# A change to a kernel

A Trainium2 kernel in raw Bass. Each change is traced through the code before it is run; then its result is given, and at the end why.

## The inputs

From the reference program:

~~~python
kernel_name = 'mk_lm_tower_d1_tok_ids768_r4_3e7bb3'
~~~

The reference program's inputs, by name, type and shape:

~~~text
x: int32 [64, 128]
fside_BSS_adj_cooc: float32 [64, 128, 128]
itok_BS_1_30519: int32 [64, 128]
fside_BSS_adj_het: float32 [64, 128, 128]
itok_BS_0_30521: int32 [64, 128]
fside_BSS_adj_isg: float32 [64, 128, 128]
itok_BS_1_30520: int32 [64, 128]
L0_tok_word_emb: float32 [30522, 192]
L0_tok_pos_emb: float32 [128, 192]
L0_tok_W_cooc: float32 [16, 192]
L0_tok_b_cooc: float32 [16]
L0_tok_W_het: float32 [16, 192]
L0_tok_b_het: float32 [16]
L0_tok_W_isg: float32 [16, 192]
L0_tok_b_isg: float32 [16]
L0_tok_W_proj: float32 [192, 240]
L0_tok_b_proj: float32 [192]
L0_tok_ln_gamma: float32 [192]
L0_tok_ln_beta: float32 [192]
L0_attn_w1: float32 [16, 3]
L0_attn_b1: float32 [16]
L0_attn_w2: float32 [16, 16]
L0_attn_b2: float32 [16]
L0_attn_w3: float32 [192, 16]
L0_attn_b3: float32 [192]
L0_attn_freq: float32 [16]
L0_attn_deltas_abs: float32 [192]
L0_attn_bias: float32 [192]
L0_ffn_Wr: float32 [8, 192]
L0_ffn_Wi: float32 [8, 768, 192]
L0_ffn_bi: float32 [8, 768]
L0_ffn_Wo: float32 [8, 192, 768]
L0_ffn_bo: float32 [8, 192]
~~~

## The kernel

This version passes the check below. Parts that the changes do not touch are left out, as marked.

~~~python
from contextlib import ExitStack
import concourse.bass as bass
from concourse import mybir
B, S, D = 64, 128, 192
V = 30522
GRAPHS, GD = 3, 16
E, F = 8, 768
D0 = 128
D1 = D - D0
PG = D1 + GRAPHS * GD
Q = 4
NQ = B // Q
# ... lines 13 to 18 left out
TS = 256
NT = (2 * B * S + E * (TS - 1)) // TS
NC = NT * TS // 128
CC = 8
# ... lines 23 to 28 stand in the diff
W3 = 3
WB = 2
ROUNDS = -(-NT // WB)
# ... lines 32 to 37 left out
NFFT = 2 * S
EPS_TOK, EPS_LN = 1e-12, 1e-5
# ... lines 40 to 43 left out
MAGIC = 12582912.0
SPARE = TS
def tower(nc, t, out):
# ... lines 47 to 49 left out
    with ctx:
        def sb(name, shape, dt=fp32):
            return ctx.enter_context(nc.sbuf_tensor(name, shape, dt))
        def sem(name):
            return ctx.enter_context(nc.semaphore(name))
        def repeat(ap, at, n):
            dims = [list(d) for d in ap.ap]
            dims.insert(at, [0, n])
            return bass.AP(tensor=ap.tensor, offset=ap.offset, ap=dims)
# ... lines 59 to 63 left out
        def after(eng, semaphore, value):
            if not isinstance(value, int) or value > 0:
                eng.wait_ge(semaphore, value)
        def steps(eng, n, body, first=1, last=0):
            for it in range(first):
                body(it)
            with eng.Fori(first, n - last) as it:
                body(it)
            for it in range(n - last, n):
                body(it)
# ... lines 74 to 81 left out
        ident = sb("ident", [128, 128])
# ... lines 83 to 85 left out
        zero_f = sb("zero_f", [128, 2, D])
        iota_f = sb("iota_f", [128, 256])
# ... lines 88 to 95 stand in the diff
        posb = sb("posb", [128, D])
        scale_shift = sb("scale_shift", [128, 2 * D])
        gamma, beta = scale_shift[:, 0:D], scale_shift[:, D:2 * D]
        wg = sb("wg", [128, 2, GRAPHS, 128])
        gbias = sb("gbias", [128, 1])
# ... lines 101 to 103 left out
        filt = sb("filt", [128, 2, 4])
        net = sb("net", [16, 16 + D + 3 + 16 + S])
        w2T, w3T, net_cols = net[:, 0:16], net[:, 16:16 + D], net[:, 16 + D:19 + D]
        w1T, net_z = net[0:3, 19 + D:35 + D], net[0:3, 35 + D:35 + D + S]
        kT = sb("kT", [128, 2, NFFT])
        emb_g = sb("emb_g", [128, 2, Q, D])
        ev_g = sb("ev_g", [128, 2, GRAPHS, Q, D])
        adj_s = sb("adj_s", [128, 2, GRAPHS, Q, 128])
        gt_s = sb("gt_s", [128, 2, KG])
        xt0 = sb("xt0", [128, 2, Q * 128])
        xt1 = sb("xt1", [128, 2, Q * 128])
        ys = sb("ys", [128, 2, Q, D])
        start = ys[:, :, :, :].rearrange("p a b d -> p (a b d)")
        pos, bproj = start[:, 0:D], start[:, D:2 * D]
        posT0, posT1 = start[:, 2 * D:2 * D + 128], start[0:D1, 2 * D + 128:2 * D + 256]
        dec = start[:, 2 * D + 256:2 * D + 512].rearrange("p (c t) -> p c t", c=2)
        sinb = start[0:16, 2 * D + 512:2 * D + 1152].rearrange("p (n t) -> p n t", n=5)
# ... lines 121 to 133 stand in the diff
        xrow = U_room[:, 0:B * XROW // 2].bitcast(bf16).rearrange("p (b x) -> p b x", b=B)
        old_adj = adj_s[:, :, :, :, :].rearrange("p a j q h -> p (a j q h)")
# ... lines 136 to 191 left out
        bank = [ctx.enter_context(nc.psum_tensor(f"bank{i}", [128, 512], fp32)) for i in range(8)]
        loaded = sem("loaded")
        ids_in = sem("ids_in")
        cast_done = sem("cast_done")
        filt_step = sem("filt_step")
        filt_in = sem("filt_in")
        filt_arg = sem("filt_arg")
        kpad_stored = sem("kpad_stored")
        kready = sem("kready")
        dec_done = sem("dec_done")
        pos_done = sem("pos_done")
# ... lines 203 to 214 stand in the diff
        gt_ready = sem("gt_ready")
        gfeat = sem("gfeat")
        gfeat_ready = sem("gfeat_ready")
        proj = sem("proj")
        proj_read = sem("proj_read")
        ln_ready = sem("ln_ready")
        rows_done = sem("rows_done")
# ... lines 222 to 225 left out
        w_out = sem("w_out")
# ... lines 227 to 260 left out
        biased = sem("biased")
        yo_ready = sem("yo_ready")
# ... lines 263 to 268 stand in the diff
        @block.sync
        def _(sp):
            n = [0]
            def load(dst, src):
                n[0] += 1
                sp.dma_start(dst, src).then_inc(loaded, 16)
            sp.dma_start(ids_i[:, :, :], t["ids"].rearrange("p (j b) -> p j b", j=1 + GRAPHS)).then_inc(ids_in, 16)
# ... lines 276 to 295 left out
            def load_adj(i, p):
                for j in range(GRAPHS):
                    sp.dma_start(adj_s[:, p, j, :, :].rearrange("p r h -> p (r h)"),
                                 t["adj"][j][bass.ds(i * Q, Q), :, :].rearrange("b (c r) h -> (b c) (r h)", r=Q)).then_inc(adj_in[p], 16)
            def load_expert(e):
                sp.dma_start(wst[:, :], t["wsrc"][bass.ds(e, 1), :, :].rearrange("e p x -> p (e x)")).then_inc(w_in, 16)
                bi, bo = parts(blob)[2], parts(blob)[5]
# ... lines 303 to 318 stand in the diff
            sp.wait_ge(kpad_stored, 32)
# ... lines 320 to 326 stand in the diff
            with sp.Fori(1, NCH // RING) as it:
                for s in range(RING):
                    sp.wait_ge(turned, it * RING + s + 1 - RING)
                    load_toep(it * RING + s, s)
            def store_rows(g):
                sp.dma_start(out_rows[bass.ds(g * GRP, GRP), :, :].rearrange("b s d -> s b d"),
                             Hs[:, bass.ds(g * GRP, GRP), :]).then_inc(h_out, 16)
                sp.wait_ge(wts_done, g + 1)
                sp.sem_inc(sp_turn, 1)
                sp.wait_ge(lo_done, QG * (g + 1))
                sp.sem_inc(sp_turn, 1)
                sp.dma_start(xtab_d[bass.ds(g * (GRP * S), GRP * S), :].rearrange("(b s) x -> s b x", s=S),
                             xrow_f[:, bass.ds(g * GRP, GRP), :]).then_inc(xrow_out, 16)
            sp.wait_ge(cast_done, 1)
# ... lines 341 to 357 left out
            def reload(it):
                for w in range(WB):
# ... lines 360 to 367 left out
                    with sp.Else():
                        sp.sem_inc(wi_in[w], 16)
                    sp.wait_ge(biased, q - WB + 1)
                    sp.sem_inc(sp_turn, 1)
                    with sp.If(e != held):
                        load_down(e, w)
                    with sp.Else():
                        sp.sem_inc(wo_in[w], 16)
# ... lines 376 to 380 left out
                sp.wait_ge(scat[h], 16 * NT)
        @block.gpsimd
# ... lines 383 to 397 stand in the diff
            def low(i, p):
                pool.wait_ge(ln_done, i + 1)
                after(pool, xn_t, i - 1)
                pool.sem_inc(pool_turn, 1)
                nc.gpsimd.tensor_copy(xn1[:, p, :].rearrange("p (b d) -> p b d", b=Q), xn[:, p, :, D0:D]).then_inc(xn1_ready, 1)
# ... lines 403 to 405 left out
                nc.gpsimd.tensor_tensor(xrow[:, b, D + D1:2 * D], xn[:, p, :, 0:D0], xrow[:, b, 0:D0], ALU.subtract).then_inc(lo_done, 1)
# ... lines 407 to 415 left out
            def add_rows(q):
# ... lines 417 to 419 left out
                for h in range(2):
                    pool.indirect_dma_start(out, bass.IndirectOffsetOnAxis(ap=id_s[:, 2 * q + h:2 * q + h + 1], axis=0), yo[:, q % RX, h, :], None,
                                            compute_op=ALU.add).then_inc(scat[h], 16)
            pool.wait_ge(xrow_out, 16 * NG)
            pool.wait_ge(w_out, 16 * E)
# ... lines 425 to 433 left out
            for q in range(NT - 2, NT):
                add_rows(q)
# ... lines 436 to 480 stand in the diff
                for j in range(GRAPHS):
                    for c in range(2):
# ... lines 483 to 507 stand in the diff
                pe.wait_ge(turned, c + 1)
                for k in range(CC):
                    n = 2 if k < CC - 1 else 1
                    last = mm(bank[6 + s % 2][:, k * B:(k + n) * B], tp[:, s % 2, k, :],
                              Ut[:, bass.ds(c * CC + k, n), :].rearrange("p c b -> p (c b)"), start=True, stop=True)
# ... lines 513 to 598 left out
            def down_tile(q):
                it, w = q // WB, q % W3
                hi, lo = parts(wbuf[q % WB])[3:5]
# ... lines 602 to 604 left out
                for h in range(2):
                    ps = bank[5 + w][:, h * D:(h + 1) * D]
# ... lines 607 to 619 left out
                    down_tile(q - 1)
            down_tile(NT - 1)
# ... lines 622 to 687 stand in the diff
                for s in range(RING):
                    turn(it, s)
            def row_parts(i, p):
                after(act, xn_t, i - 1)
                after(act, lo_done, i - 1)
                for b in range(Q):
                    last = f(xn[:, p, b, :], Hs[:, bass.ds(i * Q + b, 1), :].rearrange("p b d -> p (b d)"), ACT.Identity,
                             scale=ln3[:, 0, bass.ds(i * Q + b, 1)], bias=ln3[:, 1, bass.ds(i * Q + b, 1)])
                last.then_inc(ln_done, 1)
                act.wait_ge(ln_done, i + 1)
                f(xrow[:, bass.ds(i * Q, Q), 0:D], xn[:, p, :, :], ACT.Copy).then_inc(hi_done, 1)
            def turned_parts(i, p):
# ... lines 700 to 702 left out
                f(xnT1[:, p, :], bank[2][:, 0:2 * 128], ACT.Copy).then_inc(xnT_ready, 1)
# ... lines 704 to 731 left out
            def hidden(q, w):
                bi = parts(wbuf[q % WB])[2]
                for c in range(0, FC, 2):
                    act.wait_ge(up, FC // 2 * q + c // 2 + 1)
                    for d in (c, c + 1):
                        ps = bank[2 + c // 2][:, (d % 2) * TS:(d % 2 + 1) * TS]
# ... lines 738 to 744 left out
        def _(dve):
            v = nc.vector
            fence = dve.drain
            dve.wait_ge(loaded, 16 * N_LOADS)
# ... lines 749 to 755 left out
            v.memset(mean_w[:, :], 0.0)
            for h in range(2):
# ... lines 758 to 764 stand in the diff
                for c, first in ((0, 0), (1, 128 - D1)):
                    v.memset(wg[first:128, c, j, 0:D1 + j * GD], 0.0)
# ... lines 767 to 776 stand in the diff
                v.tensor_scalar(sinb[:, 1, :], sinb[:, 1, :], MAGIC, None, ALU.subtract)
                src = sinb[:, 0, :]
                if n:
                    dve.wait_ge(filt_in, n)
                for c in (C1, C2, C3):
                    fence()
                    v.scalar_tensor_tensor(sinb[:, 2, :], sinb[:, 1, :], -c, src, ALU.mult, ALU.add)
# ... lines 784 to 803 stand in the diff
                fence()
                v.tensor_scalar(y.bitcast(i32), y.bitcast(i32), -1.0, float(0x5F3759DF), ALU.mult, ALU.add)
                for step in range(3):
                    fence()
                    v.tensor_tensor(t, y, y, ALU.mult)
                    fence()
                    v.tensor_tensor(t, t, x, ALU.mult)
                    fence()
                    v.scalar_tensor_tensor(out_ap if step == 2 else y, t, 1.5, y, ALU.add, ALU.mult)
                fence()
            def aggregate(n):
                fence()
# ... lines 816 to 857 stand in the diff
                dve.wait_ge(conv, c + 1)
                h = Hs[:, :, bass.ds(c * CC, CC)]
                v.tensor_tensor(h, h, bank[6 + s % 2][:, :].rearrange("p (c b) -> p b c", b=B), ALU.add).then_inc(conv_read, 1)
# ... lines 861 to 865 left out
            def row_stats(first, places):
                for b in places:
                    v.bn_stats(stats[:, b, :], Hs[:, bass.ds(first + b, 1), :].rearrange("p b d -> p (b d)"))
# ... lines 869 to 875 stand in the diff
                dve.wait_ge(logits, i + 1)
                lg = bank[3 + s][:, 0:Q * E].rearrange("p (b e) -> p b e", b=Q)
# ... lines 878 to 1010 left out
            def split_hidden(q, w, blocks):
                for c in blocks:
                    dve.wait_ge(gelu, FC // 2 * q + c // 2 + 1)
                    last = v.tensor_tensor(hl[w][:, c:c + 2, :], hf[w][:, c:c + 2, :], hh[w][:, c:c + 2, :], ALU.subtract)
# ... lines 1015 to 1048 left out
    cst = np.concatenate([np.eye(128, dtype=np.float32), (r[:, None] < r[None, :]).astype(np.float32),
                          np.tile(np.arange(256, dtype=np.float32), (128, 1)), np.tile(t[::-1], (128, 1)), r[:, None],
                          (B * S + r[:, None] + 128 * (np.arange(NC) % 2)[None, :]).astype(np.float32),
                          np.ldexp(np.float32(128) + r[:, None], np.concatenate([np.arange(TG) + B * k for k in range(2)])[None, :])
                          .astype(np.float32)], axis=1)
# ... lines 1054 to 1085 left out
~~~

## The check

Each version is built for the chip and then run in the instruction-level simulator with its race detector on. The run must end, and the outputs must be finite and agree with the reference within bounds. A version can fail by a data race, a semaphore race, a deadlock, NaN or inf, wrong values, a read of memory that it has not written, or a refusal by the build. The simulator fills memory that was never written with NaN and refuses most reads of bytes that still belong to an earlier tile.

## Change 1, to the kernel above

~~~diff
--- before.py
+++ after.py
@@ -23,6 +23,21 @@
 NCH = D // CC
 RING = 4
 KG = GRAPHS * Q
+NGQ = NQ // 2
+SETS = 4
+SB = 16
+SR = GRAPHS * SB
+ND = 2 * SR
+TV = 240
+TH = TV // 2
+VROWS = V - 127 * TV
+BU = 4
+NU = ND // BU
+HOTS = 3
+ET = 8
+NE = TV // ET
+EB = 3
+LN_GROUPS = (4, 4, 4, 2, 1, 1)
 QG = 4
 GRP = QG * Q
 NG = NQ // QG
@@ -88,8 +103,14 @@
         iota_r = sb("iota_r", [128, NC, 2], bf16)
         cst = sb("cst", [128, 128 + 128 + 256 + 128 + 1 + NC + 2 * TG])
         powers = cst[:, 641 + NC:641 + NC + 2 * TG].rearrange("p (k g) -> p k g", k=2)
-        mean_w = sb("mean_w", [128, Q])
-        cs = sb("cs", [128, 2, KG])
+        mean_w = sb("mean_w", [128, 2 * SR - Q])
+        csum = sb("csum", [SR, 2, 128])
+        c_set = sb("c_set", [128, SETS, SR])
+        hot_at = sb("hot_at", [128, 3, ND])
+        hot_hi = sb("hot_hi", [128, HOTS, BU, 128])
+        g_far = sb("g_far", [ND, D])
+        gt_far = sb("gt_far", [128, 2, ND])
+        f_far = sb("f_far", [128, 2 * SB])
         ids_i = sb("ids_i", [128, 1 + GRAPHS, B], i32)
         wp0 = sb("wp0", [128, D])
         wp1 = sb("wp1", [PG, D])
@@ -121,13 +142,18 @@
         stats = sb("stats", [128, GRP, 6])
         mv = sb("mv", [128, GRP, 2])
         rs = sb("rs", [128, 3, GRP])
-        ln1 = sb("ln1", [128, Q])
-        ln2 = sb("ln2", [128, 2, 2, Q])
+        mv2 = sb("mv2", [128, GRP, 2])
+        ln1 = sb("ln1", [128, 2, 2, Q])
+        ln2 = sb("ln2", [128, 2, B])
         ln3 = sb("ln3", [128, 2, B])
         Hs = sb("Hs", [128, B, D])
         U_room = sb("U", [128, max(D * B, B * XROW // 2)])
         U = U_room[:, 0:D * B]
         Ut = U.rearrange("p (c b) -> p c b", b=B)
+        C = U[:, 0:TH * ND].rearrange("p (t m) -> p t m", m=ND)
+        far = Hs[:, B // 2:B, :].rearrange("p b d -> p (b d)")
+        E_s = far[:, 0:EB * ET * D].rearrange("p (a t d) -> p a t d", a=EB, t=ET)
+        hot_lo = far[:, EB * ET * D:EB * ET * D + HOTS * BU * TH].rearrange("p (a m t) -> p a m t", a=HOTS, m=BU)
         wst = sb("wst", [128, WE])
         blob = sb("blob", [128, BLOB])
         xrow_f = U_room[:, 0:B * XROW // 2].rearrange("p (b x) -> p b x", b=B)
@@ -203,12 +229,27 @@
         pos_t = sem("pos_t")
         pos_ts = sem("pos_ts")
         adj_in = [sem(f"adj_in{p}") for p in range(2)]
+        summed = sem("summed")
+        adj_used = sem("adj_used")
+        cs_out = sem("cs_out")
+        cturn = sem("cturn")
+        c_ready = sem("c_ready")
+        hots = sem("hots")
+        built = sem("built")
+        evac = sem("evac")
+        e_in = [sem(f"e_in{k}") for k in range(EB)]
+        streamed = sem("streamed")
+        far_out = sem("far_out")
+        far_turn = sem("far_turn")
+        far_t = sem("far_t")
+        far_feat = sem("far_feat")
+        far_ready = sem("far_ready")
+        normed1 = sem("normed1")
+        ln1_ready = sem("ln1_ready")
         emb_in = [sem(f"emb_in{p}") for p in range(2)]
-        ev_in = [sem(f"ev_in{p}") for p in range(2)]
+        ev_in = [[sem(f"ev_in{p}{j}") for j in range(GRAPHS)] for p in range(2)]
         pool_turn = sem("pool_turn")
         sp_turn = sem("sp_turn")
-        colsum = sem("colsum")
-        cs_ready = sem("cs_ready")
         emb_t = sem("emb_t")
         xt_ready = sem("xt_ready")
         gvec = sem("gvec")
@@ -263,6 +304,12 @@
         scat = [sem(f"scat{h}") for h in range(2)]
         block = ctx.enter_context(nc.Block())
         N_LOADS = 16
+        def set_quad(n):
+            return (NGQ, 0, NGQ + 4, 4)[n // 4] + n % 4
+        def ln_group(i):
+            return next(g for g in range(len(LN_GROUPS)) if i < sum(LN_GROUPS[0:g + 1]))
+        def chunk_loads(s):
+            return sum(3 if r * ET < VROWS < (r + 1) * ET else 2 for r in range(s % EB, s + 1, EB))
         def store_expert(eng, e):
             eng.wait_ge(w_lo, e + 1)
             eng.dma_start(blob_d[bass.ds(e, 1), :, :].rearrange("e p x -> p (e x)"), blob[:, :]).then_inc(w_out, 16)
@@ -303,16 +350,32 @@
                 sp.dma_start(bi, t["bi"][bass.ds(e, 1), :, :].rearrange("e p x -> p (e x)")).then_inc(w_in, 16)
                 sp.dma_start(bo,
                               t["bo"][bass.ds(e, 1), :, :].rearrange("e o x -> o (e x)").to_broadcast([128, D])).then_inc(w_in, 16)
-            load_adj(0, 0)
-            load_adj(1, 1)
-            load_expert(0)
-            with sp.Fori(0, NQ // 2 - 1) as it:
-                for p in range(2):
-                    sp.wait_ge(colsum, 2 * it + p + 1)
-                    load_adj(2 * it + p + 2, p)
-                sp.wait_ge(w_out, 16 * (it + 1))
-                sp.sem_inc(sp_turn, 1)
-                load_expert(it + 1)
+            def load_chunk(s):
+                k, t0 = s % EB, s * ET
+                if s >= EB:
+                    sp.wait_ge(streamed, s - EB + 1)
+                full = 128 if t0 + ET <= VROWS else 127
+                for p0, p1 in ((0, 112), (112, full)):
+                    src = bass.AP(tensor=t["word_emb"].tensor, offset=(p0 * TV + t0) * D, ap=[[TV * D, p1 - p0], [1, ET * D]])
+                    sp.dma_start(E_s[p0:p1, k, :, :].rearrange("p t d -> p (t d)"), src).then_inc(e_in[k], 16)
+                if t0 < VROWS < t0 + ET:
+                    n = VROWS - t0
+                    src = bass.AP(tensor=t["word_emb"].tensor, offset=(127 * TV + t0) * D, ap=[[TV * D, 1], [1, n * D]])
+                    sp.dma_start(E_s[127:128, k, 0:n, :].rearrange("p t d -> p (t d)"), src).then_inc(e_in[k], 16)
+            def next_expert(e):
+                sp.wait_ge(w_out, 16 * e)
+                load_expert(e)
+            for n in range(NQ):
+                if n >= 2:
+                    sp.wait_ge(adj_used, n - 1)
+                load_adj(set_quad(n), n % 2)
+                if n == 7:
+                    load_expert(0)
+            for s in range(NE):
+                load_chunk(s)
+                if s in (2, 7, 12, 17, 21, 25):
+                    next_expert((2, 7, 12, 17, 21, 25).index(s) + 1)
+            next_expert(E - 1)
             sp.wait_ge(kready, 2)
             sp.dma_start(kpad_d[0:D0, :], kT[:, 0, :]).then_inc(kpad_stored, 16)
             sp.dma_start(kpad_d[D0:D, :], kT[0:D1, 1, :]).then_inc(kpad_stored, 16)
@@ -320,7 +383,7 @@
             def load_toep(c, s):
                 src = bass.AP(tensor=kpad_d.tensor, offset=c * (CC * NFFT), ap=[[1, 128], [NFFT, CC], [1, 128]])
                 sp.dma_start(toep[:, s, :, :], src).then_inc(toep_in[s], 16)
-            sp.wait_ge(gvec, NQ)
+            sp.wait_ge(gvec, NGQ)
             for s in range(RING):
                 load_toep(s, s)
             store_expert(sp, E - 1)
@@ -383,15 +446,22 @@
         def _(pool):
             def gathers(i):
                 p = i % 2
+                if 0 < i <= NGQ:
+                    pool.wait_ge(ev_in[1 - p][1], 16 * Q * ((i - 1) // 2 + 1))
                 after(pool, emb_t, i - 1)
                 for b in range(Q):
                     pool.indirect_dma_start(emb_g[:, p, b, :], None, t["word_emb"],
                                             bass.IndirectOffsetOnAxis(ap=ids_i[:, 0, i * Q + b:i * Q + b + 1], axis=0)).then_inc(emb_in[p], 16)
-                after(pool, gvec, i - 1)
-                for j in range(GRAPHS):
-                    for b in range(Q):
-                        pool.indirect_dma_start(ev_g[:, p, j, b, :], None, t["word_emb"],
-                                                bass.IndirectOffsetOnAxis(ap=ids_i[:, 1 + j, i * Q + b:i * Q + b + 1], axis=0)).then_inc(ev_in[p], 16)
+                if i < NGQ:
+                    after(pool, gvec, i - 1)
+                    for j in range(GRAPHS):
+                        if j == 1:
+                            pool.wait_ge(emb_in[p], 16 * Q * (i // 2 + 1))
+                        if j == 2:
+                            pool.wait_ge(ev_in[p][0], 16 * Q * (i // 2 + 1))
+                        for b in range(Q):
+                            pool.indirect_dma_start(ev_g[:, p, j, b, :], None, t["word_emb"],
+                                                    bass.IndirectOffsetOnAxis(ap=ids_i[:, 1 + j, i * Q + b:i * Q + b + 1], axis=0)).then_inc(ev_in[p][j], 16)
             pool.wait_ge(ids_in, 16)
             for i in range(NQ):
                 gathers(i)
@@ -436,45 +506,53 @@
         @block.tensor
         def _(pe):
             mm = nc.tensor.matmul
-            pe.wait_ge(loaded, 16 * N_LOADS)
-            mm(bank[0][0:16, 0:128], w1T, net_z, start=True, stop=True).then_inc(filt_step, 1)
-            nc.tensor.transpose(bank[1][:, 0:128], pos[:, 0:D0], cst[:, 0:128])
-            nc.tensor.transpose(bank[1][0:D1, 128:256], pos[:, D0:D], cst[:, 0:128]).then_inc(pos_t, 1)
-            pe.wait_ge(pos_ts, 1)
-            mm(bank[2][:, 0:D], posT0[:, :], wp0[:, :], start=True, stop=False)
-            mm(bank[2][:, 0:D], posT1[:, :], wp1[0:D1, :], start=False, stop=True).then_inc(pos_t, 1)
-            pe.wait_ge(filt_in, 1)
-            mm(bank[0][0:16, 128:256], w2T, sinb[:, 3, :], start=True, stop=True).then_inc(filt_step, 1)
-            pe.wait_ge(filt_in, 2)
-            mm(bank[0][:, 256:384], w3T[:, 0:D0], sinb[:, 4, :], start=True, stop=True)
-            mm(bank[0][0:D1, 384:512], w3T[:, D0:D], sinb[:, 4, :], start=True, stop=True).then_inc(filt_step, 1)
-            pe.wait_ge(kready, 2)
-            pe.wait_ge(pos_done, 1)
-            pe.wait_ge(cast_done, 1)
-            def column_means(n, i, p):
-                pe.wait_ge(adj_in[p], 16 * GRAPHS * n)
-                after(pe, cs_ready, i)
-                for j in range(GRAPHS):
-                    k = p * KG + j * Q
-                    for r in range(Q):
-                        last = mm(bank[0][:, k:k + Q], adj_s[:, p, j, r, :], mean_w[:, :], start=r == 0, stop=r == Q - 1)
-                last.then_inc(colsum, 1)
-            def turn_embeddings(it, i, p):
+            def column_sums(k):
+                after(pe, c_ready, k - 1)
+                for n in range(4 * k, 4 * k + 4):
+                    pe.wait_ge(summed, n + 1)
+                    for j in range(GRAPHS):
+                        first = SR - Q - (j * SB + Q * (n % 4))
+                        last = mm(bank[4 + k % 2][0:SR, 0:128], mean_w[:, first:first + SR], adj_s[:, n % 2, j, 0, :],
+                                  start=n % 4 == 0 and j == 0, stop=n % 4 == 3 and j == GRAPHS - 1)
+                    last.then_inc(adj_used, 1)
+            def turn_sums(k):
+                pe.wait_ge(cs_out, k + 1)
+                mm(bank[4 + k % 2][:, 0:SR], csum[:, k % 2, :], ident[0:SR, 0:SR], start=True, stop=True).then_inc(cturn, 1)
+            def build(u):
+                pe.wait_ge(hots, u + 1)
+                after(pe, evac, u - 1)
+                for i in range(BU):
+                    last = mm(bank[6 * (u % 2)][:, i * TH:(i + 1) * TH], hot_hi[:, u % HOTS, i, :], hot_lo[:, u % HOTS, i, :], start=True, stop=True)
+                last.then_inc(built, 1)
+            def stream(s):
+                if s % (NE // 2) == 0:
+                    pe.wait_ge(evac, NU * (2 * s // NE + 1))
+                pe.wait_ge(e_in[s % EB], 16 * chunk_loads(s))
+                for tt in range(ET):
+                    at_t = s * ET + tt
+                    rows = 128 if at_t < VROWS else 127
+                    last = mm(bank[7][0:ND, 0:D], C[0:rows, at_t % TH, :], E_s[0:rows, s % EB, tt, :], start=at_t == 0, stop=at_t == TV - 1)
+                last.then_inc(streamed, 1)
+            def turn_embeddings(i):
+                p = i % 2
                 after(pe, xt_ready, i)
-                pe.wait_ge(emb_in[p], 16 * Q * (it + 1))
+                pe.wait_ge(emb_in[p], 16 * Q * (i // 2 + 1))
                 for b in range(Q):
                     nc.tensor.transpose(bank[1][:, b * 128:(b + 1) * 128], emb_g[:, p, b, 0:D0], ident[:, :])
                     last = nc.tensor.transpose(bank[2][0:D1, b * 128:(b + 1) * 128], emb_g[:, p, b, D0:D], ident[:, :])
                 last.then_inc(emb_t, 1)
-            def graph_vectors(it, i, p):
-                pe.wait_ge(cs_ready, i + 1)
+            def graph_vectors(i):
+                p = i % 2
+                pe.wait_ge(c_ready, 2 if i < 4 else 4)
                 after(pe, gfeat_ready, i)
-                pe.wait_ge(ev_in[p], 16 * KG * (it + 1))
                 for j in range(GRAPHS):
+                    pe.wait_ge(ev_in[p][j], 16 * Q * (i // 2 + 1))
                     for b in range(Q):
                         k = j * Q + b
-                        mm(bank[3][:, k:k + 1], ev_g[:, p, j, b, 0:D0], cs[:, p, k:k + 1], start=True, stop=True)
-                        last = mm(bank[3][:, 16 + k:17 + k], ev_g[:, p, j, b, D - 128:D], cs[:, p, k:k + 1], start=True, stop=True)
+                        c = j * SB + Q * (i % 4) + b
+                        here = c_set[:, 1 if i < 4 else 3, c:c + 1]
+                        mm(bank[3][:, k:k + 1], ev_g[:, p, j, b, 0:D0], here, start=True, stop=True)
+                        last = mm(bank[3][:, 16 + k:17 + k], ev_g[:, p, j, b, D - 128:D], here, start=True, stop=True)
                 last.then_inc(gvec, 1)
             def graph_features(i):
                 pe.wait_ge(gt_ready, i + 1)
@@ -483,25 +561,112 @@
                         last = mm(bank[3][:, 256:256 + Q], wg[:, c, j, :], gt_s[:, c, j * Q:(j + 1) * Q],
                                   start=j == 0 and c == 0, stop=j == GRAPHS - 1 and c == 1)
                 last.then_inc(gfeat, 1)
-            def project(i, p):
-                after(pe, proj_read, i - 1)
+            def project(i):
+                p = i % 2
+                after(pe, proj_read, i)
+                pe.wait_ge(xt_ready, i + 1)
                 pe.wait_ge(gfeat_ready, i + 1)
                 for b in range(Q):
-                    ps = bank[4 + 2 * p + b // 2][:, (b % 2) * D:(b % 2 + 1) * D]
+                    ps = bank[4 + b // 2][:, (b % 2) * D:(b % 2 + 1) * D]
                     mm(ps, xt0[:, p, b * 128:(b + 1) * 128], wp0[:, :], start=True, stop=False)
                     last = mm(ps, xt1[0:PG, p, b * 128:(b + 1) * 128], wp1[:, :], start=False, stop=True)
                 last.then_inc(proj, 1)
-            def pair(it):
-                for p in range(2):
-                    i = 2 * it + p
-                    turn_embeddings(it, i, p)
-                    if not (isinstance(i, int) and i == NQ - 1):
-                        column_means(it + 1 + p, i + 1, 1 - p)
-                    graph_vectors(it, i, p)
-                    graph_features(i)
-                    project(i, p)
-            column_means(1, 0, 0)
-            steps(pe, NQ // 2, pair, last=1)
+            def enter(i):
+                turn_embeddings(i)
+                graph_vectors(i)
+            def far_rows():
+                pe.wait_ge(far_out, 1)
+                for c, first in ((0, 0), (1, D - 128)):
+                    last = nc.tensor.transpose(bank[6][:, c * ND:(c + 1) * ND], g_far[:, first:first + 128], ident[0:ND, 0:ND])
+                last.then_inc(far_turn, 1)
+            def far_features():
+                pe.wait_ge(far_t, 1)
+                for k in range(2):
+                    for j in range(GRAPHS):
+                        for c in range(2):
+                            m = k * SR + j * SB
+                            last = mm(bank[0][:, k * SB:(k + 1) * SB], wg[:, c, j, :], gt_far[:, c, m:m + SB],
+                                      start=j == 0 and c == 0, stop=j == GRAPHS - 1 and c == 1)
+                last.then_inc(far_feat, 1)
+            pe.wait_ge(loaded, 16 * N_LOADS)
+            mm(bank[7][0:16, 0:128], w1T, net_z, start=True, stop=True).then_inc(filt_step, 1)
+            nc.tensor.transpose(bank[1][:, 0:128], pos[:, 0:D0], cst[:, 0:128])
+            nc.tensor.transpose(bank[1][0:D1, 128:256], pos[:, D0:D], cst[:, 0:128]).then_inc(pos_t, 1)
+            pe.wait_ge(cast_done, 1)
+            column_sums(0)
+            pe.wait_ge(pos_ts, 1)
+            mm(bank[2][:, 0:D], posT0[:, :], wp0[:, :], start=True, stop=False)
+            mm(bank[2][:, 0:D], posT1[:, :], wp1[0:D1, :], start=False, stop=True).then_inc(pos_t, 1)
+            column_sums(1)
+            turn_sums(0)
+            turn_sums(1)
+            pe.wait_ge(filt_in, 1)
+            mm(bank[7][0:16, 128:256], w2T, sinb[:, 3, :], start=True, stop=True).then_inc(filt_step, 1)
+            for u in range(0, 3):
+                build(u)
+            column_sums(2)
+            column_sums(3)
+            build(3)
+            build(4)
+            turn_sums(2)
+            turn_sums(3)
+            pe.wait_ge(filt_in, 2)
+            mm(bank[7][:, 256:384], w3T[:, 0:D0], sinb[:, 4, :], start=True, stop=True)
+            mm(bank[7][0:D1, 384:512], w3T[:, D0:D], sinb[:, 4, :], start=True, stop=True).then_inc(filt_step, 1)
+            build(5)
+            pe.wait_ge(pos_done, 1)
+            enter(0)
+            for u in range(6, 9):
+                build(u)
+            graph_features(0)
+            for u in range(9, 12):
+                build(u)
+            project(0)
+            for u in range(12, 18):
+                build(u)
+            enter(1)
+            for u in range(18, 21):
+                build(u)
+            graph_features(1)
+            for u in range(21, 24):
+                build(u)
+            project(1)
+            pe.wait_ge(kready, 2)
+            for s in range(NE // 2):
+                stream(s)
+                if s in (3, 9):
+                    enter(2 + s // 6)
+                if s in (5, 11):
+                    graph_features(2 + s // 6)
+                if s in (7, 13):
+                    project(2 + s // 6)
+            for u in range(NU, 2 * NU):
+                build(u)
+                if u == 29:
+                    enter(4)
+                if u == 32:
+                    graph_features(4)
+                if u == 35:
+                    project(4)
+            for s in range(NE // 2, NE):
+                stream(s)
+                if s == 18:
+                    enter(5)
+                if s == 20:
+                    graph_features(5)
+                if s == 22:
+                    project(5)
+            enter(6)
+            far_rows()
+            graph_features(6)
+            far_features()
+            project(6)
+            enter(7)
+            graph_features(7)
+            for i in range(NGQ, NQ):
+                turn_embeddings(i)
+                project(i - 1)
+            project(NQ - 1)
             pe.wait_ge(rows_done, NQ)
             def chunk(it, s):
                 c = it * RING + s
@@ -622,66 +787,155 @@
         @block.scalar
         def _(act):
             f = nc.scalar.activation
-            act.wait_ge(pos_t, 1)
-            f(posT0[:, :], bank[1][:, 0:128], ACT.Copy)
-            f(posT1[:, :], bank[1][0:D1, 128:256], ACT.Copy).then_inc(pos_ts, 1)
-            for n in range(2):
-                act.wait_ge(filt_arg, n + 1)
-                f(sinb[:, 3 + n, :], sinb[:, 2, :], ACT.Sin).then_inc(filt_in, 1)
-            act.wait_ge(cast_done, 1)
-            act.wait_ge(loaded, 16 * N_LOADS)
-            trow = cst[:, 512:640]
-            f(dec[:, 0, :], trow, ACT.Exp, scale=filt[:, 0, 3:4])
-            f(dec[0:D1, 1, :], trow[0:D1, :], ACT.Exp, scale=filt[0:D1, 1, 3:4]).then_inc(dec_done, 1)
-            def column_copy(i, p):
-                act.wait_ge(colsum, i + 1)
-                after(act, gvec, i - 1)
-                f(cs[:, p, :], bank[0][:, p * KG:(p + 1) * KG], ACT.Copy).then_inc(cs_ready, 1)
-            def embedding_copy(i, p):
+            def sums_out(k):
+                act.wait_ge(adj_used, 4 * (k + 1))
+                after(act, cturn, k - 1)
+                f(csum[:, k % 2, :], bank[4 + k % 2][0:SR, 0:128], ACT.Copy).then_inc(cs_out, 1)
+            def sums_in(k):
+                act.wait_ge(cturn, k + 1)
+                f(c_set[:, k, :], bank[4 + k % 2][:, 0:SR], ACT.Copy).then_inc(c_ready, 1)
+            def evacuate(u):
+                act.wait_ge(built, u + 1)
+                if u == NU:
+                    act.wait_ge(streamed, NE // 2)
+                m = (u % NU) * BU
+                f(C[:, :, m:m + BU], bank[6 * (u % 2)][:, 0:BU * TH].rearrange("p (m t) -> p t m", m=BU), ACT.Copy).then_inc(evac, 1)
+            def embedding_copy(i):
+                p = i % 2
                 act.wait_ge(emb_t, i + 1)
                 after(act, proj, i - 1)
                 f(xt0[:, p, :], bank[1][:, :], ACT.Copy)
                 f(xt1[0:D1, p, :], bank[2][0:D1, :], ACT.Copy).then_inc(xt_ready, 1)
-            def graphs(i, p):
+            def vector_copy(i):
                 act.wait_ge(gvec, i + 1)
                 f(gt_s[:, 0, :], bank[3][:, 0:KG], ACT.Copy)
                 f(gt_s[:, 1, :], bank[3][:, 16:16 + KG], ACT.Copy).then_inc(gt_ready, 1)
+            def enter(i):
+                embedding_copy(i)
+                vector_copy(i)
+            def features(i):
                 act.wait_ge(gfeat, i + 1)
-                f(xt1[D1:PG, p, :].rearrange("p (b s) -> p b s", b=Q), repeat(bank[3][D1:PG, 256:256 + Q], 2, 128), ACT.Relu,
+                f(xt1[D1:PG, i % 2, :].rearrange("p (b s) -> p b s", b=Q), repeat(bank[3][D1:PG, 256:256 + Q], 2, 128), ACT.Relu,
                   bias=gbias[D1:PG, :]).then_inc(gfeat_ready, 1)
-            def normal(i, p):
-                act.wait_ge(ln_ready, i + 1)
+            def far_copy(i):
+                b = (i - NGQ) * Q
+                f(xt1[D1:PG, i % 2, :].rearrange("p (b s) -> p b s", b=Q), repeat(f_far[D1:PG, b:b + Q], 2, 128), ACT.Copy).then_inc(gfeat_ready, 1)
+            def first_norm(i):
+                p = i % 2
+                act.wait_ge(ln1_ready, i + 1)
                 for b in range(Q):
-                    last = f(Ut[:, :, bass.ds(i * Q + b, 1)].rearrange("p c b -> p (c b)"),
-                             Hs[:, bass.ds(i * Q + b, 1), :].rearrange("p b d -> p (b d)"), ACT.Identity,
-                             scale=ln2[:, p, 0, b:b + 1], bias=ln2[:, p, 1, b:b + 1])
+                    last = f(ys[:, p, b, :], ys[:, p, b, :], ACT.Identity, scale=ln1[:, p, 0, b:b + 1], bias=ln1[:, p, 1, b:b + 1])
+                last.then_inc(normed1, 1)
+            def normal(i):
+                act.wait_ge(ln_ready, ln_group(i) + 1)
+                for b in range(Q * i, Q * (i + 1)):
+                    last = f(Ut[:, :, b:b + 1].rearrange("p c b -> p (c b)"), Hs[:, b:b + 1, :].rearrange("p b d -> p (b d)"), ACT.Identity,
+                             scale=ln2[:, 0, b:b + 1], bias=ln2[:, 1, b:b + 1])
                 last.then_inc(rows_done, 1)
             def split_hi(e):
                 act.wait_ge(w_in, 48 * (e + 1))
                 f(parts(blob)[0], wst[:, 0:WI], ACT.Copy)
                 f(parts(blob)[3], wst[:, WI:WE], ACT.Copy).then_inc(w_hi, 1)
-            def pairs(it):
-                for p in range(2):
-                    i = 2 * it + p
-                    embedding_copy(i, p)
-                    if not (isinstance(i, int) and i == NQ - 1):
-                        column_copy(i + 1, 1 - p)
-                    graphs(i, p)
-                    if p:
-                        split_hi(it)
-                    if not (isinstance(i, int) and i == 0):
-                        normal(i - 1, 1 - p)
-                if not (isinstance(it, int) and it > 0):
-                    store_expert(act, it)
-            column_copy(0, 0)
-            steps(act, NQ // 2, pairs, last=1)
+            act.wait_ge(pos_t, 1)
+            f(posT0[:, :], bank[1][:, 0:128], ACT.Copy)
+            f(posT1[:, :], bank[1][0:D1, 128:256], ACT.Copy).then_inc(pos_ts, 1)
+            act.wait_ge(filt_arg, 1)
+            f(sinb[:, 3, :], sinb[:, 2, :], ACT.Sin).then_inc(filt_in, 1)
+            sums_out(0)
+            sums_out(1)
+            sums_in(0)
+            sums_in(1)
+            act.wait_ge(filt_arg, 2)
+            f(sinb[:, 4, :], sinb[:, 2, :], ACT.Sin).then_inc(filt_in, 1)
+            trow = cst[:, 512:640]
+            f(dec[:, 0, :], trow, ACT.Exp, scale=filt[:, 0, 3:4])
+            f(dec[0:D1, 1, :], trow[0:D1, :], ACT.Exp, scale=filt[0:D1, 1, 3:4]).then_inc(dec_done, 1)
+            for u in range(0, 3):
+                evacuate(u)
+            sums_out(2)
+            sums_out(3)
+            evacuate(3)
+            evacuate(4)
+            sums_in(2)
+            sums_in(3)
+            evacuate(5)
+            enter(0)
+            for u in range(6, 9):
+                evacuate(u)
+            features(0)
+            for u in range(9, 15):
+                evacuate(u)
+            split_hi(0)
+            first_norm(0)
+            for u in range(15, 18):
+                evacuate(u)
+            enter(1)
+            for u in range(18, 21):
+                evacuate(u)
+            features(1)
+            for u in range(21, 24):
+                evacuate(u)
+            store_expert(act, 0)
+            first_norm(1)
+            for i in (2, 3):
+                enter(i)
+                split_hi(i - 1)
+                features(i)
+                store_expert(act, i - 1)
+                first_norm(i)
+            split_hi(3)
+            for u in range(NU, 30):
+                evacuate(u)
+            store_expert(act, 3)
+            enter(4)
+            for u in range(30, 33):
+                evacuate(u)
+            features(4)
+            for u in range(33, 39):
+                evacuate(u)
+            first_norm(4)
+            for u in range(39, 2 * NU):
+                evacuate(u)
+            split_hi(4)
+            enter(5)
+            store_expert(act, 4)
+            features(5)
+            split_hi(5)
+            first_norm(5)
+            store_expert(act, 5)
+            split_hi(6)
+            act.wait_ge(streamed, NE)
+            f(g_far[:, :], bank[7][0:ND, 0:D], ACT.Copy).then_inc(far_out, 1)
+            enter(6)
+            act.wait_ge(far_turn, 1)
+            f(gt_far[:, :, :], bank[6][:, 0:2 * ND].rearrange("p (c m) -> p c m", c=2), ACT.Copy).then_inc(far_t, 1)
+            features(6)
+            act.wait_ge(far_feat, 1)
+            f(f_far[D1:PG, :], bank[0][D1:PG, 0:2 * SB], ACT.Relu, bias=gbias[D1:PG, :]).then_inc(far_ready, 1)
+            enter(7)
+            first_norm(6)
+            features(7)
+            store_expert(act, 6)
+            normal(0)
+            act.wait_ge(far_ready, 1)
+            for i in range(NGQ, NQ):
+                embedding_copy(i)
+                far_copy(i)
+                first_norm(i - 1)
+                for n in {8: (1, 2), 9: (3,), 10: (4,), 11: (5, 6), 12: (7,), 14: (8, 9), 15: (10,)}.get(i, ()):
+                    normal(n)
+                if i == 13:
+                    split_hi(7)
+            first_norm(NQ - 1)
+            for n in range(11, NQ - 1):
+                normal(n)
             def turn(it, s):
                 act.wait_ge(toep_in[s], 16 * (it + 1))
                 after(act, conv, it * RING + s - 1)
                 f(tp[:, s % 2, :, :], reverse(toep[:, s, :, :]), ACT.Copy).then_inc(turned, 1)
             turn(0, 0)
             turn(0, 1)
-            normal(NQ - 1, 1)
+            normal(NQ - 1)
             for s in range(2, RING):
                 turn(0, s)
             with act.Fori(1, NCH // RING) as it:
@@ -758,7 +1012,7 @@
                 v.memset(wr1[h * D1:(h + 1) * D1, (1 - h) * E:(2 - h) * E], 0.0)
             fence()
             for b in range(Q):
-                v.memset(mean_w[b * 128 // Q:(b + 1) * 128 // Q, b:b + 1], 1.0 / 128)
+                v.memset(mean_w[b * 128 // Q:(b + 1) * 128 // Q, SR - Q + b:SR - Q + b + 1], 1.0 / 128)
             v.memset(kT[:, :, S:NFFT], 0.0)
             v.memset(wg[0:128 - D1, 1, :, :], 0.0)
             for j in range(GRAPHS):
@@ -767,10 +1021,10 @@
                     v.memset(wg[first:128, c, j, D1 + (j + 1) * GD:128], 0.0)
             v.tensor_scalar(filt[:, 0, 3:4], filt[:, 0, 0:1], -1.0, None, ALU.mult)
             v.tensor_scalar(filt[0:D1, 1, 3:4], filt[0:D1, 1, 0:1], -1.0, None, ALU.mult).then_inc(cast_done, 1)
-            for n in range(2):
+            def filter_argument(n):
                 dve.wait_ge(filt_step, n + 1)
                 fence()
-                v.tensor_scalar(sinb[:, 0, :], bank[0][0:16, n * 128:(n + 1) * 128], net_cols[:, n:n + 1], net_cols[:, 2:3], ALU.add, ALU.mult)
+                v.tensor_scalar(sinb[:, 0, :], bank[7][0:16, n * 128:(n + 1) * 128], net_cols[:, n:n + 1], net_cols[:, 2:3], ALU.add, ALU.mult)
                 fence()
                 v.tensor_scalar(sinb[:, 1, :], sinb[:, 0, :], 1.0 / TWO_PI, MAGIC, ALU.mult, ALU.add)
                 fence()
@@ -784,20 +1038,55 @@
                     src = sinb[:, 2, :]
                 fence()
                 v.tensor_scalar(sinb[:, 2, :], sinb[:, 2, :], 3.1415925, -3.1415925, ALU.min, ALU.max).then_inc(filt_arg, 1)
-            dve.wait_ge(filt_step, 3)
-            dve.wait_ge(dec_done, 1)
-            for c, n in ((0, D0), (1, D1)):
-                kk = kT[0:n, c, 0:S]
-                v.tensor_scalar(kk, bank[0][0:n, 256 + 128 * c:384 + 128 * c], filt[0:n, c, 1:2], 1.0 / NFFT, ALU.add, ALU.mult)
-                fence()
-                v.tensor_tensor(kk, kk, dec[0:n, c, :], ALU.mult)
-                fence()
-                v.tensor_tensor(kT[0:n, c, S - 1:S], kT[0:n, c, S - 1:S], filt[0:n, c, 2:3], ALU.add).then_inc(kready, 1)
-            dve.wait_ge(pos_t, 2)
-            v.tensor_tensor(posb[:, :], bank[2][:, 0:D], bproj[:, :], ALU.add).then_inc(pos_done, 1)
-            def rsqrt(n, out_ap, eps):
+            def filter_taps():
+                dve.wait_ge(filt_step, 3)
+                dve.wait_ge(dec_done, 1)
+                parts_k = ((kT[0:D0, 0, 0:S], 0, D0), (kT[0:D1, 1, 0:S], 1, D1))
+                for kk, c, n in parts_k:
+                    v.tensor_scalar(kk, bank[7][0:n, 256 + 128 * c:384 + 128 * c], filt[0:n, c, 1:2], 1.0 / NFFT, ALU.add, ALU.mult)
+                fence()
+                for kk, c, n in parts_k:
+                    v.tensor_tensor(kk, kk, dec[0:n, c, :], ALU.mult)
+                fence()
+                for kk, c, n in parts_k:
+                    v.tensor_tensor(kT[0:n, c, S - 1:S], kT[0:n, c, S - 1:S], filt[0:n, c, 2:3], ALU.add).then_inc(kready, 1)
+            def position_bias():
+                dve.wait_ge(pos_t, 2)
+                v.tensor_tensor(posb[:, :], bank[2][:, 0:D], bproj[:, :], ALU.add).then_inc(pos_done, 1)
+            def far_places():
+                dve.wait_ge(ids_in, 16)
+                vf, hi, lo = (hot_at[:, n, :] for n in range(3))
+                for k in range(2):
+                    v.tensor_copy(vf[:, k * SR:(k + 1) * SR].rearrange("p (j b) -> p j b", j=GRAPHS),
+                                  ids_i[:, 1:1 + GRAPHS, (2 + k) * SB:(3 + k) * SB])
+                fence()
+                v.tensor_scalar(hi, vf, 0.5, 1.0 / TV, ALU.add, ALU.mult)
+                fence()
+                v.tensor_scalar(hi, hi, -0.5, MAGIC, ALU.add, ALU.add)
+                fence()
+                v.tensor_scalar(hi, hi, MAGIC, None, ALU.subtract)
+                fence()
+                v.scalar_tensor_tensor(lo, hi, -float(TV), vf, ALU.mult, ALU.add)
+                fence()
+            def row_sums(k):
+                for n in range(4 * k, 4 * k + 4):
+                    dve.wait_ge(adj_in[n % 2], 16 * GRAPHS * (n // 2 + 1))
+                    a = adj_s[:, n % 2, :, :, :]
+                    v.tensor_tensor(a[:, :, 0:2, :], a[:, :, 0:2, :], a[:, :, 2:4, :], ALU.add)
+                    fence()
+                    v.tensor_tensor(a[:, :, 0, :], a[:, :, 0, :], a[:, :, 1, :], ALU.add).then_inc(summed, 1)
+            def one_hots(u):
+                h, m0, slot_u = u // NU, (u % NU) * BU, u % HOTS
+                after(dve, built, u - HOTS + 1)
+                v.tensor_tensor(hot_lo[:, slot_u, :, :], repeat(iota_f[:, h * TH:(h + 1) * TH], 1, BU), repeat(hot_at[:, 2, m0:m0 + BU], 2, TH), ALU.is_equal)
+                for i in range(BU):
+                    m = m0 + i
+                    c = c_set[:, 2 * (m // SR), m % SR:m % SR + 1]
+                    last = v.tensor_scalar(hot_hi[:, slot_u, i, :], iota_f[:, 0:128], hot_at[:, 1, m:m + 1], c, ALU.is_equal, ALU.mult)
+                last.then_inc(hots, 1)
+            def rsqrt(n, out_ap, var, eps):
                 y, t, x = rs[:, 0, 0:n], rs[:, 1, 0:n], rs[:, 2, 0:n]
-                v.tensor_scalar(x, mv[:, 0:n, 1], eps, None, ALU.add)
+                v.tensor_scalar(x, var, eps, None, ALU.add)
                 fence()
                 v.tensor_scalar(y.bitcast(i32), x.bitcast(i32), 1, None, ALU.logical_shift_right)
                 v.tensor_scalar(x, x, -0.5, None, ALU.mult)
@@ -816,42 +1105,98 @@
                 for b in range(n):
                     v.bn_aggr(mv[:, b, :], stats[:, b, :])
                 fence()
-            def moments(n, src):
-                for b in range(n):
-                    v.bn_stats(stats[:, b, :], src(b))
-                aggregate(n)
-            def rows(i, p):
+            def first_moments(i):
+                p = i % 2
                 dve.wait_ge(proj, i + 1)
                 for h in range(Q // 2):
-                    last = v.tensor_tensor(ys[:, p, 2 * h:2 * h + 2, :], bank[4 + 2 * p + h][:, 0:2 * D].rearrange("p (b d) -> p b d", b=2),
+                    last = v.tensor_tensor(ys[:, p, 2 * h:2 * h + 2, :], bank[4 + h][:, 0:2 * D].rearrange("p (b d) -> p b d", b=2),
                                            repeat(posb[:, :], 1, 2), ALU.add)
                 last.then_inc(proj_read, 1)
                 fence()
-                moments(Q, lambda b: ys[:, p, b, :])
-                rsqrt(Q, ln1[:, :], EPS_TOK)
-                h = lambda b: Hs[:, bass.ds(i * Q + b, 1), :].rearrange("p b d -> p (b d)")
                 for b in range(Q):
-                    v.scalar_tensor_tensor(ys[:, p, b, :], ys[:, p, b, :], mv[:, b, 0:1], gamma[:, :], ALU.subtract, ALU.mult)
+                    v.bn_stats(stats[:, b, :], ys[:, p, b, :])
+                aggregate(Q)
+                rsqrt(Q, ln1[:, p, 0, :], mv[:, 0:Q, 1], EPS_TOK)
+                v.scalar_tensor_tensor(ln1[:, p, 1, :], mv[:, 0:Q, 0], -1.0, ln1[:, p, 0, :], ALU.mult, ALU.mult).then_inc(ln1_ready, 1)
+            def hidden_rows(i):
+                p, g = i % 2, ln_group(i)
+                at_i = (i - sum(LN_GROUPS[0:g])) * Q
+                dve.wait_ge(normed1, i + 1)
+                h = Hs[:, i * Q:(i + 1) * Q, :]
+                v.tensor_tensor(ys[:, p, :, :], ys[:, p, :, :], repeat(gamma[:, :], 1, Q), ALU.mult)
+                fence()
+                v.tensor_tensor(h, ys[:, p, :, :], repeat(beta[:, :], 1, Q), ALU.add)
                 fence()
                 for b in range(Q):
-                    v.scalar_tensor_tensor(h(b), ys[:, p, b, :], ln1[:, b:b + 1], beta[:, :], ALU.mult, ALU.add)
-                fence()
-                moments(Q, h)
-                after(dve, rows_done, i - 1)
-                rsqrt(Q, ln2[:, p, 0, :], EPS_LN)
-                v.scalar_tensor_tensor(ln2[:, p, 1, :], mv[:, 0:Q, 0], -1.0, ln2[:, p, 0, :], ALU.mult, ALU.mult).then_inc(ln_ready, 1)
-                fence()
+                    v.bn_stats(stats[:, Q + b, :], h[:, b, :])
+                fence()
+                for b in range(Q):
+                    v.bn_aggr(mv2[:, at_i + b, :], stats[:, Q + b, :])
+                fence()
+                n = LN_GROUPS[g] * Q
+                if at_i + Q == n:
+                    b = slice((i + 1) * Q - n, (i + 1) * Q)
+                    rsqrt(n, ln2[:, 0, b], mv2[:, 0:n, 1], EPS_LN)
+                    v.scalar_tensor_tensor(ln2[:, 1, b], mv2[:, 0:n, 0], -1.0, ln2[:, 0, b], ALU.mult, ALU.mult).then_inc(ln_ready, 1)
+                    fence()
             def split_lo(e):
                 dve.wait_ge(w_hi, e + 1)
                 hi_up, lo_up, _, hi_down, lo_down, _ = parts(blob)
                 v.tensor_tensor(lo_up, wst[:, 0:WI], hi_up, ALU.subtract)
                 v.tensor_tensor(lo_down, wst[:, WI:WE], hi_down, ALU.subtract).then_inc(w_lo, 1)
-            def pairs(it):
-                rows(2 * it, 0)
-                if not (isinstance(it, int) and it > 0):
-                    split_lo(it)
-                rows(2 * it + 1, 1)
-            steps(dve, NQ // 2, pairs, last=1)
+            filter_argument(0)
+            far_places()
+            row_sums(0)
+            row_sums(1)
+            filter_argument(1)
+            dve.wait_ge(c_ready, 1)
+            for u in range(0, 3):
+                one_hots(u)
+            row_sums(2)
+            row_sums(3)
+            position_bias()
+            for u in range(3, 6):
+                one_hots(u)
+            filter_taps()
+            for u in range(6, 12):
+                one_hots(u)
+            dve.wait_ge(c_ready, 3)
+            for u in range(12, 15):
+                one_hots(u)
+            first_moments(0)
+            split_lo(0)
+            for u in range(15, 21):
+                one_hots(u)
+            hidden_rows(0)
+            for u in range(21, 24):
+                one_hots(u)
+            first_moments(1)
+            for u in range(24, 27):
+                one_hots(u)
+            hidden_rows(1)
+            for i in (2, 3):
+                split_lo(i - 1)
+                first_moments(i)
+                hidden_rows(i)
+            split_lo(3)
+            for u in range(27, 39):
+                one_hots(u)
+            first_moments(4)
+            for u in range(39, 45):
+                one_hots(u)
+            hidden_rows(4)
+            for u in range(45, 48):
+                one_hots(u)
+            split_lo(4)
+            first_moments(5)
+            split_lo(5)
+            hidden_rows(5)
+            split_lo(6)
+            first_moments(6)
+            for i in range(7, NQ):
+                first_moments(i)
+                hidden_rows(i - 1)
+            hidden_rows(NQ - 1)
             split_lo(E - 1)
             def add_conv(it, s):
                 c = it * RING + s
@@ -869,7 +1214,7 @@
             def scales(first, n):
                 aggregate(n)
                 at_g = bass.ds(first, n)
-                rsqrt(n, ln3[:, 0, at_g], EPS_LN)
+                rsqrt(n, ln3[:, 0, at_g], mv[:, 0:n, 1], EPS_LN)
                 v.scalar_tensor_tensor(ln3[:, 1, at_g], mv[:, 0:n, 0], -1.0, ln3[:, 0, at_g], ALU.mult, ALU.mult).then_inc(moments_done, 1)
                 fence()
             def choices(i, s):
~~~

### Trace

**Step 1. Hunks in order.**
- Constants: NGQ=8, SB=16, SR=48, ND=96, TV=240, TH=120, VROWS=42, BU=4, NU=24, HOTS=3, ET=8, NE=30, EB=3.
- Buffers: `cs` goes. `mean_w` is widened to 92. `csum`, `c_set`, `hot_at`, `hot_hi`, `g_far`, `gt_far`, `f_far`, `mv2` are new. `ln1`, `ln2` are reshaped. `C` aliases U; `E_s` and `hot_lo` alias the upper half of Hs.
- Semaphores: many new; `ev_in` is split per graph; `colsum` and `cs_ready` go.
- SP: adjacency in `set_quad` order, embedding table in 30 chunks, experts interleaved, `gvec` wait lowered to 8.
- Pool: event gathers only for i<8, throttled.
- PE: column sums in banks 4/5, builds in 0/6, stream in 7, projections in 4/5, filter in 7.
- ACT: matching copies, first norm, far features.
- DVE: row sums, one-hots, split layer norm, grouped second norm.

**Step 2. Alias sizes.** `C` needs 120*96=11520 of 12288 elements. `E_s` takes 3*8*192=4608 and `hot_lo` 3*4*120=1440, together 6048 of 32*192=6144. Both fit. Known SBUF growth is near 11.5 KiB, mostly `hot_hi` at 6144 bytes. The total needs left-out allocations and cannot be formed.

**Step 3. Column sums.** Is the sliding window right? The nonzero column is 44+b and `first = 44-(16j+4(n%4))`, so the result lands in row 16j+4(n%4)+b. For n%4=3, j=2, first=0; for n%4=0, j=0 the slice ends at 92. One start and one stop cover the twelve matmuls, each writing all 48 rows. Bank 4 at k=2 waits `c_ready` 1, so `sums_in(0)` has read it. `csum` slot 0 at k=2 waits `cturn` 1. `turn_sums(0)` waits `cs_out` 1. `set_quad` gives quads 8-11, 0-3, 12-15, 4-7, matching `c_set` indices 1 and 3 for near rows and 0 and 2 for far rows.

**Step 4. Adjacency slots.** Load n waits `adj_used` n-1, meaning quad n-2 was consumed. DVE waits 48*(n//2+1) on `adj_in`, all three DMAs of each load. A fence separates the two in-place adds. No partial DMA count is trusted.

**Step 5. Index split.** hi = round((v+0.5)/240-0.5). With lo=0 the fraction is about -0.498; with lo=239 it is +0.498. Neither reaches a tie, and fp32 spacing near 127 is about 8e-6. `lo` is in 0..239 and the iota has 256 columns. Each dependent operation has a fence. The two pointer scalars of `hot_hi` are both fp32, and so have the same dtype, as the Trainium skill's VectorE page requires.

**Step 6. Build ring.** `one_hots(u)` waits built u-2, so build u-3 is finished before its slot returns. Build u waits evac u-1, so evacuation u-2 of that bank is done. Output is 4*120=480 columns, one bank. Evacuation 24 waits `streamed` 15 before overwriting `C`; `stream(15)` waits evac 48, `stream(0)` evac 24. The one-hots wait `c_ready` 1 for m<48 and 3 from u=12.

**Step 7. Table chunks.** Rows of partition 127 end at t=42. Chunks 0..4 load 128 partitions; chunk 5 loads 127 and then two rows of partition 127; later chunks 127. The matmul uses 128 rows only for `at_t < 42`. `chunk_loads(5)` is slot 2, chunks 2 and 5: 2+3=5, awaited as 80. Chunk s reuses its slot after `streamed` s-2. The largest near address, 126*240+239=30479, is inside V. No unwritten partition is read.

**Step 8. Bank 7.** Could streaming overwrite filter values still being read? `filter_taps` reads the bank before its final `kready` increments, and PE executes `pe.wait_ge(kready, 2)` before `stream(0)`. Nothing else writes bank 7 during the 240-matmul group. ACT copies it after `streamed` 30.

**Step 9. Start area in ys.** `first_moments(0)` writes elements 0..767, over pos, bproj, posT and part of dec. `position_bias` and `filter_taps` precede it on DVE, and their waits `pos_t` 2 and `filt_step` 3 cover PE's reads. The sinb area falls to `first_moments(1)`, also later.

**Step 10. Projection and norm buffers.** Project i waits `proj_read` i, so sharing banks 4/5 is sound. Before project(0), `gfeat_ready` 1 follows `sums_in(3)` in ACT's FIFO. `ln1` and ys of parity p are rewritten at i after `hidden_rows(i-2)` waited `normed1`. Embedding copy i waits `proj` i-1. Bank 3 is guarded by `gfeat_ready`, `gt_ready`.

**Step 11. Deadlock, beginning.** DVE `filter_argument(1)` needs PE past `turn_sums(1)`; ACT supplies `cs_out` after the first Sin. ACT then waits `filt_arg` 2, which DVE reaches after `row_sums(1)`. Builds 0..2 precede column sums 2 and 3, and DVE emits one-hots 0..2 before `row_sums(2)`. DVE's `first_moments(0)` follows one-hot 14 and needs only project(0), after build 11. `split_lo(0)` needs evac 14, whose hot exists. `first_moments(1)` follows hot 23, enough for project(1).

**Step 12. Deadlock, middle and end.** After chunk 2 SP waits store 0, which needs no stream. After 7 it waits store 1, needing `features(2)`, hence stream 5. After 12, store 2 needs stream 11. After 17, store 3 needs stream 14 and evac 29. After 21, store 4 needs stream 18. After 25, store 5 needs stream 22. Every needed chunk is already issued. `first_moments(4)` follows hot 38, while project(4) follows build 35; no cycle appears.

**Step 13. Far rows.** PE order is enter(6), `far_rows`, graph_features(6), `far_features`; ACT follows the same order. Bank 6 has been evacuated. Transposed chunks start at 0 and 64, as near vectors do, and column k*16+b equals `(i-NGQ)*Q+b`. ACT waits `far_ready` before `far_copy(8)`.

**Step 14. Upper Hs and Ut.** The first upper write is `hidden_rows(8)`, after `first_moments(9)` waits `proj` 10, well past stream 29. `normal(0)` writes Ut after ACT waited `streamed` 30. The calls cover 0, 1-2, 3, 4, 5-6, 7, 8-9, 10, 11-14 and 15, all sixteen. `normal(4)` at i=10 needs `hidden_rows(7)`, which needs proj 9 and normed1 8; both precede it. `normal(8)` at i=14 needs `hidden_rows(11)`, needing proj 13 and normed1 12, also available. Group 0 fills 16 slots of `mv2`.

**Step 15. Pool and removed waits.** `gathers(8)` waits `ev_in[1][1]` 256, reached by i=7. Gather i waits `emb_t` or `gvec` i-1, so slots are free. ACT's removed `loaded` and `cast_done` waits are covered by `pos_t` and `filt_arg`. SP's `gvec` 8 is after the last ev_g read; it does not cover emb_g. Where toep lives is left out: 16384 bytes fit ev_g's 18432, while emb_g has 6144 and adj_s 12288.

**Step 16. Weighing.** No printed line gives a fault. The riskiest access is the table and one-hot data inside Hs, closed by `dve.wait_ge(proj, i + 1)` before `hidden_rows(8)`. Residual risk is the unseen toep placement and the space total. The forecast is a pass.

Verdict before the run: it passes the check (chance of passing: 82 in 100).

### Result

The version deadlocked.

~~~text
DeadlockException: Deadlock detected!
simulate(): machine quiescent with 11 timeline(s) still parked — deadlock:
  Core 0: PE waits for DVE, DVE waits for PE.
  The program has branches, so an instruction said to be still to come may never run.
  Core 0: PE is stuck at I-2802 (EventSemaphore, just before kernel.py:571): proj_read (Sem150) is 2 and must be >= 3. DVE I-12742 (TensorTensor, kernel.py:1112) would add 1, but comes 1 instruction after I-12741, where DVE is stuck; 13 more instructions would add to it.
  Core 0: DVE is stuck at I-12741 (TensorTensor, kernel.py:1112): proj (Sem149) is 2 and must be >= 3. PE I-2810 (Matmult, kernel.py:572) would add 1, but comes 8 instructions after I-2802, where PE is stuck; 13 more instructions would add to it.
  Core 0: PL is stuck at I-849 (RegisterMove, just before kernel.py:453): emb_t (Sem143) is 3 and must be >= 4. PE I-2838 (Matmult, kernel.py:542) would add 1, but comes 33 instructions after I-2802, where PE is stuck; 12 more instructions would add to it.
  Core 
~~~

## Trying a fix

PE's line: `proj_read` is 2 and must reach 3, so PE is in `project(3)`. DVE's line: `proj` is 2 and must reach 3, so `first_moments(2)` awaits the third projection. `project(2)` was never issued. The change's stream loop calls `project(2 + s // 6)` at `s in (7, 13)`: 7 // 6 is 1 and 13 // 6 is 2, giving 3 and 4 instead of 2 and 3. Pool's line follows: `emb_t` is 3 because `enter(3)` stands later, at s=9. The calls must name 2 and 3, which `1 + s // 6` does. Weakening `proj_read` would leave the wrong index in the call to `project`. The same formula is right for `enter` at 3, 9 and `graph_features` at 5, 11; the other interleaved calls name their indices as literals.

~~~diff
--- before.py
+++ after.py
@@ -640,5 +640,5 @@
                     graph_features(2 + s // 6)
                 if s in (7, 13):
-                    project(2 + s // 6)
+                    project(1 + s // 6)
             for u in range(NU, 2 * NU):
                 build(u)
~~~

At s=7 `project(2)` waits for `proj_read` 2, already reached, and its `proj` 3 releases `first_moments(2)`. At s=13 `project(3)` follows `graph_features(3)`, and `project(4)` then occurs once, after build 35. No buffer or count is added. Recounting the later expert, far-row and norm waits shows no further cycle. The remaining risk lies in code not yet reached, chiefly unseen aliases such as the place of `toep`. A pass is likely. Chance of passing: 86 in 100.

The patched version passed the check.

The run confirms that the index was the fault and that no second failure of the check lay behind it; the patched version was not run on a chip. The patch cures the fault: `project(1 + s // 6)` issues quads 2 and 3. It adds no wait and gives up no part of the change. The forecast's remark on the place of `toep` rested on left-out lines, and the pass shows no failure there.

## Why change 1 failed

The deciding rule is that a stage reached through counting semaphores has to be issued once for each index (or, where its data are already in place, as in `reload`, its increment given by a `sem_inc`), in the order in which its consumer counts. A count carries no index, and a wait on one cannot supply a stage that the producer's queue omits.

Before the change, `pair(it)` set `i = 2 * it + p` once and passed that `i` to `turn_embeddings`, `graph_vectors`, `graph_features` and `project`, so the projections could not skip one. The unrolled schedule computes the index separately at each call.

A chip would hang too (not run): the waits in the code are unsatisfiable in queue order, and the Trainium skill's "Debugging Trainium Hangs" names unsatisfiable semaphore waits as a hang cause.

The trace in hindsight. Step 12 went wrong. It checked expert stores against stream chunks and ended "no cycle appears", but it does not evaluate the argument of `project(2 + s // 6)`. Two divisions would have shown the skipped quad. Its line that project(4) follows build 35 is incomplete for the same reason: the failing code also lists a `project(4)` at s=13, before build 24.

Step 10 reasoned about "Project i" as if every i were issued once, in order. Listing PE's calls from the failing code gives 0, 1, 3, 4, 4, 5, 6, then 7 to 15. Set beside DVE's `first_moments` 0 to 15, the missing 2 shows at once. Both lists have sixteen entries, so a bare count of increments would not reveal it; the order and the index do.

Step 14's progress argument for later quads, and step 16's forecast of a pass, rested on that unchecked order. Step 16's "No printed line gives a fault" is false: the diff prints `project(2 + s // 6)`. Among the numbers that hold on a recount are evac 24 and 48, the 80 awaited for chunk 5, and the alias sizes.

To carry over. When a change issues pipeline stages from an unrolled schedule through an index formula such as `2 + s // 6`, evaluate the formula at every listed s and write out each engine's sequence of indices. Equal totals of increments do not show that each index is issued once and in order.
